# A change to a kernel

A Trainium2 kernel in raw Bass. Each change is traced through the code before it is run; then its result is given, and at the end why.

## The inputs

From the reference program:

~~~python
kernel_name = 'mk_xattn_seq_d1_seqx_r4_1eb0af'
~~~

The reference program's inputs, by name, type and shape:

~~~text
x: float32 [16, 128, 320]
ctx_768: float32 [16, 128, 192]
L0_xattn_Wq: float32 [320, 320]
L0_xattn_Wk: float32 [192, 320]
L0_xattn_Wv: float32 [192, 320]
L0_xattn_Wq_ca: float32 [4, 320]
L0_xattn_Wk_ca: float32 [192, 320]
L0_xattn_Wv_ca: float32 [192, 320]
L0_xattn_Wout: float32 [320, 320]
L0_xattn_b_out: float32 [320]
~~~

## The kernel

This version passes the check below. Parts that the changes do not touch are left out, as marked.

~~~python
from contextlib import ExitStack
import concourse.bass as bass
from concourse import mybir
F32 = mybir.dt.float32
F32R = mybir.dt.float32r
BF16 = mybir.dt.bfloat16
U32 = mybir.dt.uint32
ACT = mybir.ActivationFunctionType
ALU = mybir.AluOpType
AX = mybir.AxisListType
B, S, HID = 16, 128, 320
CAD, T = 192, 4
HEADS = 8
D = HID // HEADS
SCALE = float(D) ** -0.5
KEYS = S - T
PAIRS = B // 2
KC = 3 * D
NC = 3
PAD = KC * NC
HT = HEADS * T
XP = 128
XC = 3
CP = 2
QC = 2 * KC
KL = HID - QC
# ... lines 27 to 30 left out
Q_SLOTS, K_SLOTS = (0, 0, 1), (0, 1, 0)
STACK = 16 * 9
# ... lines 33 to 38 left out
BIAS_ROW = 96
# ... lines 40 to 46 left out
        self.j, self.a, self.b, self.kind = j, a, b, kind
        self.par = b % 2
    def lin(self, per, off=0):
        if self.a == 0:
            return per * self.b + off
        return self.j * (per * self.a) + (per * self.b + off)
    def half(self, per, off=0):
# ... lines 54 to 58 left out
class Ring:
    def __init__(self, prologue, first, mid, last, epilogue):
        self.lists = dict(prologue=prologue, first=first, mid=mid, last=last, epilogue=epilogue)
    def no(self, at, name):
        n = {k: len(v) for k, v in self.lists.items()}
        if at == "prologue":
            k = self.lists["prologue"].index(name)
            return k, k % 2
        if at == "epilogue":
            k = n["prologue"] + n["first"] + (PAIRS - 2) * n["mid"] + n["last"]
            k += self.lists["epilogue"].index(name)
            return k, k % 2
        k = self.lists[at.kind].index(name)
        if at.kind == "first":
            k += n["prologue"]
            return k, k % 2
        k += n["prologue"] + n["first"] - n["mid"]
        return at.lin(n["mid"], k), (n["mid"] * at.b + k) % 2
    def ago(self, at, name):
        if at.kind == "first":
            return self.no("prologue", name)
        mid, back = self.lists["mid"], len(self.lists["mid"]) - self.lists["mid"].index(name)
        assert mid[-back:] == self.lists["first"][-back:]
        start = len(self.lists["prologue"]) + len(self.lists["first"]) - len(mid)
        return at.lin(len(mid), start - back), (len(mid) * at.b + start - back) % 2
LATE_D = [["v2T"], ["VW0", "VW1"], ["VW2", "VW3"], ["CA1"]]
def of_a(end, front):
    return end * ["P3T"] + front * ["QM", "QT01", "MT", "XG", "V0", "V1"]
def of_d(late, end, front):
    return (end * ["hsT0"] + ["PV0"] + late * LATE_D[0] + end * ["out0"]
# ... lines 89 to 97 stand in the diff
    with ExitStack() as stack:
        def sb(name, shape, dt=F32):
            return stack.enter_context(nc.sbuf_tensor(name, shape, dt))
        def ps(name, dt=F32):
            return stack.enter_context(nc.psum_tensor(name, [128, 512], dt))
        def sem(name):
            return stack.enter_context(nc.semaphore(name))
        wq = sb("wq", [XP, XC, QW])
        probsT = wq[:].rearrange("p c n -> p (c n)")[:, 0:HEADS * S].rearrange("p (h n) -> p h n", h=HEADS)
        wqT = sb("wqT", [XP, NC, PAD])
        probs = wqT[:].rearrange("p c n -> p (c n)")[:, 0:HEADS * S].rearrange("p (h n) -> p h n", h=HEADS)
        raw_kv = sb("raw_kv", [XP, 2 * CP * HID])
        wk = raw_kv[:, 0:CP * HID].rearrange("p (c n) -> p c n", c=CP)
        wv = raw_kv[:, CP * HID:].rearrange("p (c n) -> p c n", c=CP)
        hs = raw_kv[:, 0:2 * XC * XP].rearrange("p (b n) -> p b n", b=2)
        by_head = raw_kv[:, 2 * XC * XP:2 * XC * XP + 2 * HEADS * HT] \
            .rearrange("p (b h n) -> p b h n", b=2, h=HEADS)
# ... lines 115 to 121 stand in the diff
        wk_r = sb("wk_r", [XP, 2 * CP - 1, HID], F32R)
        wv_r = sb("wv_r", [XP, 2 * CP - 1, HID], F32R)
# ... lines 124 to 130 stand in the diff
        ca_rest = sb("ca_rest", [S, B * T])
        ca_parts = sb("ca_parts", [S, 2, B * T], BF16)
        ca_stack = sb("ca_stack", [S, B, 4, 32], BF16)
        ca_rows = sb("ca_rows", [128, B, S], BF16)
        ca_now = sb("ca_now", [128, 2, 4, S], BF16)
        ca_less = sb("ca_less", [128, 4, S], BF16)
        k2_blocks = sb("k2_blocks", [KC, NC, B, 3 * T])
        v2_blocks = sb("v2_blocks", [KC, NC, B, HT])
        g_blocks = sb("g_blocks", [KC, NC, B, 3, HT])
        vw_parts = [sb(f"vw_part{i}", [128, B // 4, HID], F32R) for i in range(2)]
        vw_stack = sb("vw_stack", [128, B, HID], F32R)
        x_sb = sb("x_sb", [S, 2, 2, HID])
        x_h = sb("x_h", [KC, NC, 2 * S])
        xT = sb("xT", [XP, XC, 2 * S])
        ctxT = sb("ctxT", [XP, CP, 2 * S])
        xT_r = [sb(f"xT_r{i}", [XP, XC, 2 * S], F32R) for i in range(2)]
        ctxT_r = [sb(f"ctxT_r{i}", [XP, CP, 2 * S], F32R) for i in range(2)]
        q_parts = [sb(f"q_part{i}", [KC, NC, 2 * S], F32R) for i in range(2)]
        k_parts = [sb(f"k_part{i}", [KC, NC, 2 * KEYS], F32R) for i in range(2)]
# ... lines 150 to 155 stand in the diff
        m_parts = sb("m_parts", [S, 2, 2 * HT], BF16)
        m_stack = sb("m_stack", [S, 2, HEADS, 32], BF16)
        m_rows = sb("m_rows", [128, 2, 2, S], BF16)
        neg_max = sb("neg_max", [S, HEADS])
        max_rest = sb("max_rest", [S, HEADS])
        recip = sb("recip", [S, 2, HEADS])
        xg = sb("xg", [S, 2, HEADS, HT + 1])
        hsT_r = [sb(f"hsT_r{i}", [XP, 2, XC, S], F32R) for i in range(2)]
        scores3 = sb("scores3", [S, 2, HT])
# ... lines 165 to 168 left out
        p3 = sb("p3", [S, 2, HT])
        probs3 = sb("probs3", [S, 2, 4, HT], F32R)
        probs3T = sb("probs3T", [128, 2, S], F32R)
        scores = [ps("scores0"), ps("scores1")]
# ... lines 173 to 195 left out
        w_parts = sem("w_parts")
# ... lines 197 to 200 left out
        q_low = sem("q_low")
        k_high = sem("k_high")
        q_stacked = sem("q_stacked")
        k_stacked = sem("k_stacked")
# ... lines 205 to 219 left out
        d_drained = sem("d_drained")
        scored = sem("scored")
# ... lines 222 to 225 left out
        exped = sem("exped")
# ... lines 227 to 238 left out
        def g_out(masked, src, r):
            for c in range(NC):
                heads = 3 if c < 2 else 2
# ... lines 242 to 253 left out
        def unit(at, k):
            return at.lin(4, k)
# ... lines 256 to 264 left out
        def _(sp):
            def load_x(row, par):
                sp.dma_start(x_sb[:, par], x[bass.ds(row, 2)].rearrange("b s h -> s b h")) \
                    .then_inc(loaded_x[par], 16)
# ... lines 269 to 272 left out
            def load_ctx(pair):
                sp.dma_start(ctxT[:].rearrange("p c n -> p (c n)"),
                             ctx_cols[bass.ds(pair, 1)].rearrange("o p n -> (o p) n")) \
                    .then_inc(loaded_ctx, 16)
            def load_xh(pair):
                sp.dma_start(x_h[:].rearrange("p c n -> p (c n)"),
                             x_heads[bass.ds(pair, 1)].rearrange("o p n -> (o p) n")) \
                    .then_inc(loaded_xh, 16)
            def store(b, row):
                sp.dma_start(out[bass.ds(row, 1)].rearrange("b s h -> (b s) h"), out_sb[:, b, :]) \
                    .then_inc(out_free[b], 16)
            def stack_heads(parts, slots, stack_sb, done):
                for slot, part in enumerate(slots):
                    for j in range(3):
                        chunks = NC if j < HEADS - 6 else NC - 1
                        sp.dma_start(
                            stack_sb[D * slot:D * slot + D].bitcast(F32)[:, 3 * j:3 * j + chunks, :]
                                .rearrange("p h n -> p (h n)"),
                            parts[part][D * j:D * j + D].bitcast(F32)[:, 0:chunks, :]
                                .rearrange("p c n -> p (c n)")).then_inc(done, 16)
            load_xT(0)
            sp.dma_start(caQ[:, :], ca_picked).then_inc(loaded_ca, 16)
            load_ctx(0)
            sp.dma_start(caT[:], ca_cols).then_inc(loaded_caT, 16)
            sp.dma_start(wk_ca[:], Wk_ca).then_inc(loaded_wk_ca, 16)
            sp.dma_start(wk[:], Wk).then_inc(loaded_wk, 16)
            sp.dma_start(wv[:], Wv).then_inc(loaded_wv, 16)
            load_xh(0)
            sp.dma_start(wv_ca[:], Wv_ca).then_inc(loaded_wv_ca, 16)
# ... lines 302 to 316 stand in the diff
                return value if isinstance(value, int) else sp.snap(value)
            def body(at):
                more, ahead = at.kind != "last", at.a != 0 or at.b + 2 < PAIRS
                first = at.kind == "first"
                if not first:
                    before = [fixed(at.lin(2, b - 2)) for b in range(2)]
                    out_made = [fixed(RING_D.no(at, f"out{b}")[0] + 1) for b in range(2)]
                    if more:
# ... lines 325 to 331 stand in the diff
                    ctx_done = fixed(at.lin(CTX_SPLIT, 2 * CTX_SPLIT))
                    xg_made = fixed(RING_A.no(at, "XG")[0] + 1)
                if not first:
                    for b in range(2):
                        sp.wait_ge(d_drained, out_made[b])
                        store(b, before[b])
                    if more:
                        load_x(row, 1 - at.par)
                if more and ahead:
                    sp.wait_ge(x_split, x_done)
                    load_xT(pair)
                    sp.wait_ge(ctx_split, ctx_done)
                    load_ctx(pair)
                if more:
                    sp.wait_ge(d_drained, k_made)
                    stack_heads(k_parts, K_SLOTS, k_stack[1 - at.par], k_stacked)
                    sp.wait_ge(q_low, q_made)
                    stack_heads(q_parts, Q_SLOTS, q_stack[1 - at.par], q_stacked)
                if more and ahead:
                    sp.wait_ge(a_filled, xg_made)
                    load_xh(pair)
# ... lines 353 to 358 stand in the diff
                body(At(j, 2, 2, "mid"))
            body(At(0, 0, PAIRS - 3, "mid"))
            body(At(0, 0, PAIRS - 2, "mid"))
            body(At(0, 0, PAIRS - 1, "last"))
            for b in range(2):
                sp.wait_ge(d_drained, RING_D.no("epilogue", f"out{b}")[0] + 1)
                store(b, B - 2 + b)
            for b in range(2):
                sp.wait_ge(out_free[b], 16 * (PAIRS + 1))
        @block.gpsimd
        def _(pool):
# ... lines 370 to 380 left out
            gp.memset(zeros[:], 0.0).then_inc(zeroed, 1)
            gp.memset(xg[:, :, :, HT:HT + 1], 1.0).then_inc(made, 1)
# ... lines 383 to 385 left out
            def split(src, rest, parts, base, done):
                gp.tensor_tensor(parts[:, 0, :], src, zeros[:, 0:2 * HT], ALU.add).then_inc(done, 1)
                pool.wait_ge(done, base + 1)
                gp.tensor_tensor(rest[:, :], src, parts[:, 0, :], ALU.subtract).then_inc(done, 1)
                pool.wait_ge(done, base + 2)
                gp.tensor_tensor(parts[:, 1, :], rest[:, :], zeros[:, 0:2 * HT], ALU.add) \
                    .then_inc(done, 1)
                pool.wait_ge(done, base + 3)
# ... lines 394 to 405 left out
            def stack_m(at):
                base = at.lin(9, 9)
                pool.wait_ge(a_drained, RING_A.no(at, "MT")[0] + 1)
# ... lines 409 to 418 left out
            def low_weight(w, parts, full, n):
                pool.wait_ge(w_high, n)
                gp.tensor_tensor(parts[:, full + 1:], w[:, 0:full], parts[:, 0:full], ALU.subtract) \
                    .then_inc(w_parts, 1)
                pool.wait_ge(w_parts, 2 * n - 1)
                gp.tensor_tensor(parts[64:XP, full], w[64:XP, full], parts[64:XP, full],
                                 ALU.subtract).then_inc(w_parts, 1)
                pool.wait_ge(w_parts, 2 * n)
# ... lines 427 to 433 left out
            def body(at):
# ... lines 435 to 438 left out
                else:
                    pool.wait_ge(d_drained, RING_D.ago(at, "PV3")[0] + 1)
# ... lines 441 to 444 left out
                if at.kind == "first":
                    pool.wait_ge(d_drained, RING_D.no(at, "VW3")[0] + 1)
                    stack_values(gp, 0)
                pool.wait_ge(d_drained, RING_D.no(at, "PV2")[0] + 1)
                twice(0)
                if at.kind == "last":
                    pool.wait_ge(d_drained, RING_D.no(at, "PV3")[0] + 1)
# ... lines 452 to 454 left out
        def _(act):
            def copy(dst, src, scale=1.0):
                return nc.scalar.activation(dst, src, ACT.Copy, scale=scale)
            def piece(at, name):
                n, bank = RING_A.no(at, name)
# ... lines 460 to 462 left out
            act.dma_start(hmask[:].rearrange("p c h t -> p (c h t)"), masks_in) \
                .then_inc(loaded_own, 16)
            act.dma_start(wqT[0:KC], WqT).then_inc(loaded_wqT, 16)
            act.wait_ge(loaded_xT, 16)
            copy(xT_r[0][:], xT[:]).then_inc(x_split, 1)
            act.wait_ge(loaded_wq, 16)
            copy(wq_r[:, 0:XC], wq[:]).then_inc(wq_split, 1)
            act.wait_ge(loaded_ctx, 16)
            copy(ctxT_r[0][:], ctxT[:]).then_inc(ctx_split, 1)
            def high_weight(w, parts, full):
                copy(parts[:, 0:full + 1], w[:]).then_inc(w_high, 1)
            act.wait_ge(loaded_wk, 16)
            high_weight(wk, wk_r, CP - 1)
            def setup(r):
                act.wait_ge(loaded_own, 16)
                act.wait_ge(g_filled, r + 1)
                g_out(copy, scores[1] if r == 0 else turned[1], r) \
                    .then_inc(g0_made if r == 0 else g2_made, 1)
            def front(at, name):
                par = 0 if at == "prologue" else 1 - at.par
                src = piece(at, name)
                if name == "MT":
                    ins = copy(m[:, :].rearrange("k (b n) -> k b n", b=2),
                               src[:, 0:2 * XP].rearrange("k (b n) -> k b n", b=2)[:, :, M_ROW:])
                elif name == "XG":
# ... lines 488 to 507 stand in the diff
                    ins = copy(k_parts[0][:, 0:2, :], bank_d[bank][0:KC, 0:4 * KEYS]
                               .rearrange("p (c n) -> p c n", c=2))
                ins.then_inc(k_high, 1)
            def values(src, par, b):
                copy(v_sb[0:KEYS, par, b, :, 0:D],
                     src[0:KEYS, 0:HID].rearrange("k (h d) -> k h d", h=HEADS)).then_inc(a_drained, 1)
            def values_before(at, b):
                n, bank = RING_A.ago(at, f"V{b}")
                act.wait_ge(a_filled, n + 1)
                values(bank_a[bank], at.par, b)
            def high_x(at):
                act.wait_ge(a_filled, RING_A.ago(at, "QT01")[0] + 1)
                act.wait_ge(loaded_xT, at.lin(16, 32))
                copy(xT_r[0][:], xT[:]).then_inc(x_split, 1)
            def high_ctx(at):
                act.wait_ge(a_filled, RING_A.ago(at, "V1")[0] + 1)
                act.wait_ge(loaded_ctx, at.lin(16, 32))
                copy(ctxT_r[0][:], ctxT[:]).then_inc(ctx_split, 1)
            def high_hidden(at, b):
                if b == 0:
                    n, bank = RING_D.no(at, "hsT0")
                    act.wait_ge(d_filled, n + 1)
                    src = bank_d[bank]
                else:
                    act.wait_ge(hidden_turned, at.lin(1))
                    src = scores[1]
                copy(hsT_r[0][:, b], src[:, 0:XC * S].rearrange("p (c n) -> p c n", c=XC)) \
# ... lines 535 to 541 left out
            def exps(n, keys):
                for half in range(2):
                    act.wait_ge(maxed, n * 2 + (half + 1))
                    for h in range(4 * half, 4 * half + 4):
                        k = h % 4
                        last = nc.scalar.activation(
                            probs[:, h, 0:keys], scores[half][:, k * keys:(k + 1) * keys], ACT.Exp,
                            bias=neg_max[:, h:h + 1])
                    last.then_inc(exped, 1)
            def turned_copy(n, keys):
                for half in range(2):
                    act.wait_ge(turned_full, n * 2 + (half + 1))
                    copy(probsT[0:keys, 4 * half:4 * half + 4, :],
                         turned[half][0:keys, :].rearrange("k (h q) -> k h q", h=4)) \
# ... lines 556 to 569 stand in the diff
            def exps3(at):
                act.wait_ge(less3_made, at.lin(1, 1))
                nc.scalar.activation(exp3[:], less3[:], ACT.Exp, scale=SCALE).then_inc(exp3_made, 1)
            def copy_probs3(at):
                src = piece(at, "P3T")
                copy(probs3T[:, :, :], src[:, 0:2 * S].rearrange("p (b n) -> p b n", b=2)) \
                    .then_inc(a_drained, 1)
            def body(at):
                more, first = at.kind != "last", at.kind == "first"
                if first:
                    exps_turned(unit(at, 0))
                if more:
# ... lines 582 to 585 left out
                if more:
                    high_ctx(at)
                if first:
                    act.wait_ge(loaded_wout, 16)
                    high_weight(wout, wout_r, XC - 1)
                if not first:
                    exps_turned(unit(at, 0))
                if not first:
                    high_hidden(at, 0)
                    copy_probs3(at)
                    high_hidden(at, 1)
                if more:
                    high_keys(at, "KT2")
                exps_turned(unit(at, 1))
                exps(unit(at, 2), KEYS)
                if more:
                    high_keys(at, "KT01")
                    front(at, "QM")
                    front(at, "QT01")
                    front(at, "MT")
                turned_copy(unit(at, 2), KEYS)
                if more:
                    exps3(at)
                exps(unit(at, 3), KEYS)
                if more:
                    front(at, "XG")
                else:
                    exps3(at)
                turned_copy(unit(at, 3), KEYS)
            pairs(act, body)
            for b in range(2):
                act.wait_ge(last_turned, b + 1)
                copy(hsT_r[0][:, b], scores[b][:, 0:XC * S].rearrange("p (c n) -> p c n", c=XC)) \
# ... lines 619 to 622 left out
        def _(dve):
            v = nc.vector
            def copy(dst, src):
                return v.tensor_copy(dst, src)
            def piece(at, name):
                n, bank = RING_D.no(at, name)
# ... lines 629 to 642 left out
            def low_x():
                dve.wait_ge(x_split, 1)
                v.tensor_tensor(xT_r[1][:], xT[:], xT_r[0][:], ALU.subtract).then_inc(x_split, XC)
# ... lines 646 to 676 left out
            def g_heads():
                dve.wait_ge(g_filled, 2)
                for c in range(NC):
                    width = T * (3 if c < 2 else 2)
                    shape = [KC, B, 3, width]
                    last = v.tensor_tensor(
# ... lines 683 to 687 left out
            def pick_first(src):
                for j in range(4):
                    rows = slice(32 * j, 32 * j + 32)
                    copy(ca_now[rows, :, j, :], src[rows].bitcast(BF16)[:, 0:2 * S]
                         .rearrange("p (b q) -> p b q", b=2))
            def pick_ca(row):
                for j in range(4):
                    rows = slice(32 * j, 32 * j + 32)
                    copy(ca_now[rows, :, j, :], ca_rows[rows, bass.ds(row, 2), :])
            def late(at, step):
                for name in LATE_D[step]:
                    src = piece(at, name)
                    if name == "v2T":
                        for c in range(NC):
                            rows = KC if c < NC - 1 else BIAS_ROW
                            ins = v.tensor_tensor(
                                v2_blocks[0:rows, c].rearrange("p b (h t) -> p b h t", h=HEADS),
                                src[0:rows, c * B * T:(c + 1) * B * T]
                                    .rearrange("p (b t) -> p b t", b=B)
                                    .unsqueeze(2).broadcast_to([rows, B, HEADS, T]),
                                hmask[0:rows, c].unsqueeze(1).broadcast_to([rows, B, HEADS, T]),
                                ALU.mult)
                    elif name == "CA1":
                        ins = ca_rows_out(src, 1)
                    else:
                        n = int(name[2])
                        copy(vw_parts[0][:, n, :], src[:, 0:HID]).then_inc(vw_high, 1)
                        dve.wait_ge(vw_high, n + 1)
                        ins = v.tensor_tensor(vw_parts[1][:, n, :], src[:, 0:HID],
                                              vw_parts[0][:, n, :], ALU.subtract)
                    ins.then_inc(d_drained, 1)
            def low_q(at, name):
                n, bank = RING_A.no(at, name)
                dve.wait_ge(a_drained, n + 1)
                c = slice(0, 2) if name == "QT01" else slice(2, 3)
                rows = KC if name == "QT01" else KL
                v.scalar_tensor_tensor(q_parts[1][0:rows, c, :],
                                       bank_a[bank][0:rows, 0:(c.stop - c.start) * 2 * S]
                                       .rearrange("p (c n) -> p c n", n=2 * S), SCALE,
                                       q_parts[0][0:rows, c, :], ALU.mult, ALU.subtract) \
# ... lines 728 to 736 stand in the diff
                                              k_parts[0][:, 0:2, :], ALU.subtract)
                    else:
                        ins = v.tensor_tensor(k_parts[1][0:KL, 2, :], src[0:KL, 0:2 * KEYS],
                                              k_parts[0][0:KL, 2, :], ALU.subtract)
                else:
                    ins = copy(m_rows[:, :, :, :],
                               src[:, 0:2 * S].bitcast(BF16)
                                   .rearrange("p (b g n) -> p b g n", b=2, g=2))
                ins.then_inc(d_drained, 1)
            def maxima(n, keys):
                for half in range(2):
                    dve.wait_ge(scored, n * 2 + (half + 1))
                    v.tensor_reduce(neg_max[:, 4 * half:4 * half + 4],
                                    scores[half][:, 0:4 * keys].rearrange("q (h k) -> q h k", h=4),
                                    AX.X, ALU.max, negate=True).then_inc(maxed, 1)
            def split_max(at, b):
# ... lines 753 to 758 left out
                copy(part[:, :, :, :, 0], whole).then_inc(max_split, 1)
# ... lines 760 to 763 left out
                copy(part[:, :, :, :, 1], rest).then_inc(max_split, 1)
# ... lines 765 to 767 left out
            def place(at, b):
                dve.wait_ge(stack_turned, at.lin(2, b + 1))
                src = scores[0].bitcast(BF16)
                for j in range(4):
                    rows = slice(32 * j, 32 * j + 32)
                    last = copy(ca_less[rows, j, :], src[rows, 0:S])
                last.then_inc(placed, 1)
            def norm(at, k):
                n = unit(at, k)
                if k < 2:
                    src = piece(at, f"PV{k}")[:, 0:HEADS * (HT + 1)] \
                        .rearrange("q (h n) -> q h n", h=HEADS)
                    v.reciprocal(recip[:, k, :], src[:, :, HT]).then_inc(inverted, 1)
                    dve.wait_ge(inverted, n + 1)
                    v.tensor_tensor(by_head[:, k], src[:, :, 0:HT],
                                    recip[:, k, :].unsqueeze(2).broadcast_to([S, HEADS, HT]),
                                    ALU.mult).then_inc(d_drained, 1)
# ... lines 785 to 788 left out
                v.tensor_tensor(hs[:, k - 2, 0:HID].rearrange("q (h d) -> q h d", h=HEADS),
                                src[:, :, 0:D],
                                recip[:, k % 2, :].unsqueeze(2).broadcast_to([S, HEADS, D]),
                                ALU.mult).then_inc(d_drained, 1)
            def over_heads(at, k):
                dve.wait_ge(d_drained, RING_D.no(at, f"PV{k}")[0] + 1)
# ... lines 795 to 804 left out
            def softmax3_end(at):
# ... lines 806 to 810 left out
                v.tensor_tensor(p3[:].rearrange("q b (h t) -> q (b h) t", t=T), exp3[:],
                                sum3[:, 1, :].unsqueeze(2).broadcast_to([S, 2 * HEADS, T]),
                                ALU.mult).then_inc(probs3_made, 1)
                dve.wait_ge(probs3_made, at.lin(3, 1))
                wide = p3[:].unsqueeze(2).broadcast_to([S, 2, 2, HT])
                copy(probs3[:, :, 0:2, :], wide).then_inc(probs3_made, 1)
# ... lines 817 to 819 left out
            def low_hidden(at, b):
                src = piece(at, "hsT0") if b == 0 else scores[1]
                dve.wait_ge(hs_high, at.lin(2, b - 1))
                v.tensor_tensor(hsT_r[1][:, b], src[:, 0:XC * S].rearrange("p (c n) -> p c n", c=XC),
                                hsT_r[0][:, b], ALU.subtract) \
                    .then_inc(d_drained if b == 0 else hidden_low, 1)
# ... lines 826 to 830 left out
            def finish(at, b, par):
# ... lines 832 to 838 left out
                v.tensor_tensor(out_sb[:, b, :], src[:, 0:HID], x_sb[:, par, b, :], ALU.add) \
                    .then_inc(d_drained, 1)
            def stack_m():
                dve.wait_ge(a_drained, RING_A.no("prologue", "MT")[0] + 1)
                copy(m_parts[:, 0, :], m[:, :]).then_inc(m_step, 1)
# ... lines 844 to 847 left out
                copy(m_parts[:, 1, :], m_rest[:, :]).then_inc(m_step, 1)
# ... lines 849 to 851 left out
                for slot, part in enumerate(M_PART):
                    dst = m_stack[:, :, :, T * slot:T * slot + T].rearrange("k b h t -> k (b h) t")
                    if part == 2:
                        v.tensor_tensor(dst, wide[2], wide[1], ALU.subtract).then_inc(m_step, 1)
                    else:
                        copy(dst, wide[part]).then_inc(m_step, 1)
            dve.wait_ge(loaded_ca, 16)
            stack_ca()
            low_wq()
# ... lines 861 to 878 stand in the diff
                if not first:
                    low_hidden(at, 0)
                split_max(at, 1)
                if more:
                    norm(at, 0)
# ... lines 884 to 886 left out
                if not more:
# ... lines 888 to 893 left out
                if more:
                    front(at, "KT2")
                maxima(unit(at, 2), KEYS)
# ... lines 897 to 900 left out
                if more:
                    norm(at, 1)
                    over_heads(at, 1)
                    front(at, "KT01")
                    softmax3_start(at)
                    low_q(at, "QM")
                    low_q(at, "QT01")
# ... lines 908 to 939 left out
        def _(pe):
            mm = nc.tensor.matmul
# ... lines 942 to 946 left out
            def fill_d(at, name):
                n, bank = RING_D.no(at, name)
                if not (isinstance(n, int) and n < 2):
                    pe.wait_ge(d_drained, n - 1)
                return bank_d[bank]
            def got_a(at, name):
                pe.wait_ge(a_drained, RING_A.no(at, name)[0] + 1)
            def got_d(at, name):
                pe.wait_ge(d_drained, RING_D.no(at, name)[0] + 1)
            def turn(dst, src, rows, eye=None):
                return nc.tensor.transpose(dst, src, (ident if eye is None else eye)[0:rows, 0:rows])
            def passes(dst, steps, stationary, moving, first=True, last=True):
                for i, (w, half, c) in enumerate(steps):
                    ins = mm(dst, stationary(w, half, c), moving(w, half, c),
                             start=first and i == 0, stop=last and i == len(steps) - 1)
                return ins
            def setup(name):
                if name == "k2T":
                    project_ca(fill_a("prologue", name), wk_ca, loaded_wk_ca).then_inc(a_filled, 1)
                    return
                r = int(name[1])
                dst = (scores[1], turned[0], turned[1])[r]
                got_a("prologue", "k2T")
                pe.wait_ge(loaded_wqT, 16)
                for c in range(NC):
                    rows, heads = (KC, 3) if c < 2 else (HID - 2 * KC, 2)
                    width = B * heads * T
                    last = mm(dst[0:KC, c * B * 3 * T:c * B * 3 * T + width],
                              wqT[0:rows, c, r * KC:(r + 1) * KC],
                              k2_blocks[0:rows, c, :, 0:heads * T], start=True, stop=True)
                last.then_inc(g_filled, 1)
# ... lines 978 to 986 left out
            def late(at, step):
                for name in LATE_D[step]:
# ... lines 989 to 991 left out
                    elif name[:2] == "VW":
                        pe.wait_ge(loaded_wh, 16)
                        pe.wait_ge(bias_made, 2)
                        got_d(at, "v2T")
                        n = int(name[2])
                        for c in range(NC):
                            rows = KC if c < NC - 1 else BIAS_ROW + 1
                            last = mm(dst[:, 0:HID],
                                      v2_blocks[0:rows, c, 4 * n:4 * n + 4, :]
                                          .rearrange("p b n -> p (b n)"),
                                      wout_heads[0:rows, c, :], start=c == 0, stop=c == NC - 1)
# ... lines 1003 to 1010 left out
            def front(at, name):
                par = 0 if at == "prologue" else 1 - at.par
                split = (lambda per: per) if at == "prologue" else (lambda per: at.lin(per, 2 * per))
                a = name in RING_A.lists["prologue"]
                dst = (fill_a if a else fill_d)(at, name)
                if name in ("QM", "QT01"):
                    if name == "QM":
                        pe.wait_ge(x_split, split(X_SPLIT))
                    for i, q in enumerate((2,) if name == "QM" else (0, 1)):
                        rows = XP if q == 2 else KC
                        last = passes(dst[0:rows, i * 2 * S:(i + 1) * 2 * S], X_PASSES,
# ... lines 1022 to 1028 stand in the diff
                        for r in range(NC):
                            heads = 3 if r < 2 else 2
                            last = mm(dst[:, (HEADS * b + 3 * r) * HT:(HEADS * b + 3 * r + heads) * HT],
                                      x_h[:, r, b * S:(b + 1) * S],
                                      g_blocks[:, r, bass.ds(row + b, 1), 0:heads, :]
                                          .rearrange("p b j n -> p (b j n)"),
# ... lines 1035 to 1041 stand in the diff
                    if name == "KT2":
                        pe.wait_ge(ctx_split, split(CTX_SPLIT))
                    for i, k in enumerate((0, 1) if name == "KT01" else (2,)):
                        rows = KL if k == 2 else KC
                        last = passes(dst[0:rows, i * 2 * KEYS:(i + 1) * 2 * KEYS], C_PASSES,
                                      lambda w, half, c: wk_r[:, w, K_CHUNKS[k]],
                                      lambda w, half, c: ctxT_r[half][:, c, :]
                                      .rearrange("p (b k) -> p b k", b=2)[:, :, 0:KEYS])
                elif name in ("V0", "V1"):
                    b = int(name[1])
                    last = passes(dst[0:KEYS, 0:HID], C_PASSES,
                                  lambda w, half, c: ctxT_r[half][:, c, b * S:b * S + KEYS],
                                  lambda w, half, c: wv_r[:, w, :])
                else:
                    pe.wait_ge(m_step, split(9))
# ... lines 1057 to 1063 left out
            def channel_scores(n, at, b):
                for half in range(2):
                    for k in range(4):
                        last = mm(scores[half][:, k * S:(k + 1) * S],
                                  ca_now[:, b, k, :], m_rows[:, b, half, :],
                                  start=True, stop=True)
                    last.then_inc(scored, 1)
            def turn_stack(at, b):
                pe.wait_ge(max_split, at.lin(8, 4 * b + 4))
                turn(scores[0].bitcast(BF16)[:, 0:S],
                     ca_stack[:, bass.ds(at.lin(2, b), 1)].rearrange("q o j n -> q (o j n)"),
                     S, ident16).then_inc(stack_turned, 1)
            def scores_turned(at, b):
                pe.wait_ge(placed, at.lin(2, b + 1))
                for half in range(2):
# ... lines 1079 to 1089 stand in the diff
                                  q_stack[at.par][:, PLACE[4 * half + k], tok],
                                  k_stack[at.par][:, PLACE[4 * half + k], keys],
                                  start=True, stop=True)
                    last.then_inc(scored, 1)
            def turn_probs(n, keys):
                for half in range(2):
                    pe.wait_ge(exped, n * 2 + (half + 1))
                    for k in range(4):
                        last = turn(turned[half][0:keys, k * S:(k + 1) * S],
                                    probs[:, 4 * half + k, 0:keys], S)
                    last.then_inc(turned_full, 1)
            def weigh(at, k):
                n, b, keys = unit(at, k), k % 2, S if k < 2 else KEYS
                dst = fill_d(at, f"PV{k}")
                for h in range(HEADS):
                    if h % 4 == 0 and k < 2:
                        pe.wait_ge(exped, n * 2 + (h // 4 + 1))
                    elif h % 4 == 0:
                        pe.wait_ge(turned_out, at.lin(4, 2 * b + (h // 4 + 1)))
                    if k < 2:
                        last = mm(dst[:, h * (HT + 1):(h + 1) * (HT + 1)], probsT[:, h, :],
                                  xg[:, b, h, :], start=True, stop=True)
                    else:
                        last = mm(dst[:, h * (D + 1):(h + 1) * (D + 1)], probsT[0:keys, h, :],
                                  v_sb[0:keys, at.par, b, h, :], start=True, stop=True)
                    if k == 3 and h == 2 and at.kind != "last":
# ... lines 1116 to 1129 left out
            def turn_last(b):
                pe.wait_ge(hs_twice, 2 * (PAIRS - 1) + b + 1)
                turn_chunks(scores[b], b).then_inc(last_turned, 1)
# ... lines 1133 to 1139 left out
            def add_probs3(at, b, dst, **group):
# ... lines 1141 to 1150 left out
                return mm(dst[:, 0:HID], probs3T[:, b, :],
                          vw_stack[:, bass.ds(seq, 1), :].rearrange("p g n -> p (g n)"), **group)
            def add_hidden(at, b, dst, first, last):
                if at == "epilogue":
                    pe.wait_ge(last_low, b + 1)
                elif b == 0:
                    got_d(at, "hsT0")
                else:
                    pe.wait_ge(hidden_low, at.lin(1))
                pe.wait_ge(w_parts, 6)
                for i, (w, half, c) in enumerate(X_PASSES):
                    ins = mm(dst[:, 0:HID], hsT_r[half][:, b, c, :], wout_r[:, w, :],
# ... lines 1163 to 1165 left out
                return ins
# ... lines 1167 to 1171 left out
            for _ in range(WARM):
                mm(scores[1][:, :], ca_now[:, 0, 0, :], ca_now[:, 0, :, :].rearrange("p j q -> p (j q)"),
                   start=True, stop=True)
            setup("k2T")
            pe.wait_ge(made, 3)
            pe.wait_ge(wq_split, 3)
            front("prologue", "QM")
# ... lines 1179 to 1202 stand in the diff
            def body(at):
                more, first = at.kind != "last", at.kind == "first"
                scores_turned(at, 0)
                channel_scores(unit(at, 1), at, 1)
                if not first:
                    turn_probs3(at)
# ... lines 1209 to 1218 left out
                if more:
                    front(at, "KT2")
# ... lines 1221 to 1227 left out
                    project(at, 1)
                weigh(at, 1)
                if more:
                    front(at, "KT01")
                    front(at, "QM")
                    front(at, "QT01")
# ... lines 1234 to 1244 stand in the diff
                    got_d(at, "MsT")
                    pe.wait_ge(exped, unit(at, 3) * 2 + 2)
                    channel_scores(unit(at, 4), at.next(), 0)
                turn_probs(unit(at, 3), KEYS)
                if more:
                    if first:
                        late(at, 3)
                    front(at, "V0")
                    front(at, "V1")
# ... lines 1254 to 1265 left out
def kernel(**inputs):
# ... lines 1267 to 1271 left out
    def by_chunks(a, chunks, rows):
        full = np.zeros((chunks * rows,) + a.shape[1:], a.dtype)
# ... lines 1274 to 1291 left out
    for h in range(HEADS):
        rows = slice(h * D, (h + 1) * D)
# ... lines 1294 to 1322 left out
~~~

## The check

Each version is built for the chip and then run in the instruction-level simulator with its race detector on. The run must end, and the outputs must be finite and agree with the reference within bounds. A version can fail by a data race, a semaphore race, a deadlock, NaN or inf, wrong values, a read of memory that it has not written, or a refusal by the build. The simulator fills memory that was never written with NaN and refuses most reads of bytes that still belong to an earlier tile.

## Change 1, to the kernel above

~~~diff
--- before.py
+++ after.py
@@ -89,9 +89,9 @@
             + front * ["KT2"] + late * LATE_D[1] + end * ["out1"] + ["PV1"]
             + front * ["KT01"] + late * LATE_D[2] + front * ["MsT"] + ["PV2"]
             + late * LATE_D[3] + ["PV3"])
-RING_A = Ring(["k2T", "QM", "QT01", "MT", "V0", "V1", "XG"],
+RING_A = Ring(["k2T", "QM", "MT", "QT01", "V0", "V1", "XG"],
               of_a(0, 1), of_a(1, 1), of_a(1, 0), ["P3T"])
-RING_D = Ring(["CA0", "KT2", "MsT", "KT01"],
+RING_D = Ring(["CA0", "MsT", "KT2", "KT01"],
               of_d(1, 0, 1), of_d(0, 1, 1), of_d(0, 1, 0), ["out0", "out1"])
 def attention(nc, x, x_cols, x_heads, ctx_cols, ca_cols, ca_picked, Wq, WqT, Wk, Wv, Wk_ca,
               Wv_ca, Wout, Wout_heads, masks_in, out):
@@ -115,7 +115,8 @@
         wout = sb("wout", [XP, XC, HID])
         out_sb = wout[:].rearrange("p c n -> p (c n)")[:, 0:2 * HID].rearrange("p (b n) -> p b n", b=2)
         started = sb("started", [XP, 2])
-        wk_ca = sb("wk_ca", [CAD // 2, 2, PAD])
+        raw_ca = sb("raw_ca", [XP, 6 * KEYS])
+        wk_ca = raw_ca[0:CAD // 2, 0:2 * PAD].rearrange("p (r n) -> p r n", r=2)
         wv_ca = sb("wv_ca", [CAD // 2, 2, PAD])
         wout_heads = sb("wout_heads", [KC, NC, HID])
         wq_r = sb("wq_r", [XP, 2 * XC - 1, QW], F32R)
@@ -124,7 +125,7 @@
         wout_r = sb("wout_r", [XP, 2 * XC - 1, HID], F32R)
         ident = sb("ident", [128, 128])
         ident16 = sb("ident16", [128, 128], BF16)
-        zeros = sb("zeros", [128, XC * 2 * S])
+        zeros = sb("zeros", [128, 2 * HT])
         hmask = sb("hmask", [KC, NC, HEADS, T])
         caT = sb("caT", [CAD // 2, 2, B * T])
         caQ = sb("caQ", [S, B * T])
@@ -150,6 +151,12 @@
         qm_last = sb("qm_last", [XP, 2 * S])
         q_stack = [sb(f"q_stack{i}", [KC, HEADS, 2 * S], F32R) for i in range(2)]
         k_stack = [sb(f"k_stack{i}", [KC, HEADS, 2 * KEYS], F32R) for i in range(2)]
+        first_q = x_sb[:].rearrange("p a b n -> p (a b n)")[:, 2 * HID:2 * HID + 4 * S] \
+            .rearrange("p (c n) -> p c n", c=2)
+        first_q2 = sb("first_q2", [KL, 2 * S])
+        k_last = sb("k_last", [KL, 2, 2, KEYS])
+        k_blocks = [t[0:KC, 0:6 * KEYS].rearrange("p (c j k) -> p c j k", c=2, j=3)
+                    for t in (wqT[:].rearrange("p c n -> p (c n)"), raw_ca[:])]
         v_sb = sb("v_sb", [S, 2, 2, HEADS, D + 1])
         m = sb("m", [S, 2 * HT])
         m_rest = sb("m_rest", [S, 2 * HT])
@@ -302,15 +309,10 @@
             sp.dma_start(wout[:], Wout).then_inc(loaded_wout, 16)
             sp.dma_start(wout_heads[:], Wout_heads).then_inc(loaded_wh, 16)
             load_x(0, 0)
-            load_x(2, 1)
             sp.wait_ge(x_split, X_SPLIT)
             load_xT(1)
             sp.wait_ge(ctx_split, CTX_SPLIT)
             load_ctx(1)
-            sp.wait_ge(q_low, 2)
-            stack_heads(q_parts, Q_SLOTS, q_stack[0], q_stacked)
-            sp.wait_ge(d_drained, RING_D.no("prologue", "KT01")[0] + 1)
-            stack_heads(k_parts, K_SLOTS, k_stack[0], k_stacked)
             sp.wait_ge(a_filled, RING_A.no("prologue", "XG")[0] + 1)
             load_xh(1)
             def fixed(value):
@@ -325,7 +327,7 @@
                         row = fixed(at.lin(2, 2))
                 if more:
                     k_made = fixed(RING_D.no(at, "KT01")[0] + 1)
-                    q_made = fixed(at.lin(2, 4))
+                    q_made = fixed(at.lin(2, 2))
                 if more and ahead:
                     pair = fixed(at.lin(1, 2))
                     x_done = fixed(at.lin(X_SPLIT, 2 * X_SPLIT))
@@ -353,6 +355,8 @@
                 if first:
                     sp.wait_ge(d_drained, RING_D.no(at, "VW3")[0] + 1)
                     stack_values(sp, 1)
+                    sp.wait_ge(scored, 8)
+                    load_x(2, 1)
             body(At(0, 0, 0, "first"))
             with sp.Fori(0, (PAIRS - 2) // 2 - 1) as j:
                 body(At(j, 2, 1, "mid"))
@@ -488,20 +492,23 @@
                     ins = copy(xg[:, :, :, 0:HT],
                                src.rearrange("k (b h n) -> k b h n", b=2, h=HEADS))
                 else:
-                    if at != "prologue":
-                        act.wait_ge(q_stacked, at.lin(STACK, STACK))
+                    early = at == "prologue"
+                    if not early and at.kind != "first":
+                        act.wait_ge(q_stacked, at.lin(STACK))
+                    high = first_q if early else q_parts[0]
+                    high_last = first_q2[:, :] if early else q_parts[0][0:KL, 2, :]
                     if name == "QT01":
-                        ins = copy(q_parts[0][:, 0:2, :],
+                        ins = copy(high[0:KC, 0:2, :],
                                    src[0:KC, :].rearrange("p (c n) -> p c n", c=2), SCALE)
                     else:
                         copy(qm_last[:, :], src[:, 0:2 * S], SCALE)
-                        ins = copy(q_parts[0][0:KL, 2, :], src[0:KL, 0:2 * S], SCALE)
+                        ins = copy(high_last, src[0:KL, 0:2 * S], SCALE)
                 ins.then_inc(a_drained, 1)
             def high_keys(at, name):
                 n, bank = RING_D.no(at, name)
                 act.wait_ge(d_filled, n + 1)
-                if at != "prologue":
-                    act.wait_ge(k_stacked, at.lin(STACK, STACK))
+                if at.kind != "first":
+                    act.wait_ge(k_stacked, at.lin(STACK))
                 if name == "KT2":
                     ins = copy(k_parts[0][0:KL, 2, :], bank_d[bank][0:KL, 0:2 * KEYS])
                 else:
@@ -556,14 +563,12 @@
                         .then_inc(turned_out, 1)
             act.wait_ge(a_drained, RING_A.no("prologue", "k2T")[0] + 1)
             front("prologue", "QM")
-            front("prologue", "QT01")
-            high_keys("prologue", "KT2")
             front("prologue", "MT")
             setup(0)
-            high_keys("prologue", "KT01")
             act.wait_ge(loaded_wv, 16)
             high_weight(wv, wv_r, CP - 1)
             setup(2)
+            front("prologue", "QT01")
             values(piece("prologue", "V0"), 0, 0)
             values(piece("prologue", "V1"), 0, 1)
             front("prologue", "XG")
@@ -728,9 +733,22 @@
                     .then_inc(q_low, 1)
             def front(at, name):
                 src = piece(at, name)
-                if name in ("KT01", "KT2"):
-                    dve.wait_ge(k_high, (1 if name == "KT2" else 2) if at == "prologue"
-                                else at.lin(2, 3 if name == "KT2" else 4))
+                if at == "prologue" and name == "KT01":
+                    for j in range(3):
+                        for b in range(2):
+                            ins = v.tensor_scalar(
+                                k_blocks[b][:, :, j],
+                                src[0:KC, 0:4 * KEYS]
+                                    .rearrange("p (c b k) -> p b c k", c=2, b=2)[:, b],
+                                hmask[:, 0, j, 0:1], None, ALU.mult)
+                elif at == "prologue" and name == "KT2":
+                    for j in range(2):
+                        ins = v.tensor_scalar(
+                            k_last[:, j],
+                            src[0:KL, 0:2 * KEYS].rearrange("p (b k) -> p b k", b=2),
+                            hmask[0:KL, 0, j, 0:1], None, ALU.mult)
+                elif name in ("KT01", "KT2"):
+                    dve.wait_ge(k_high, at.lin(2, 1 if name == "KT2" else 2))
                     if name == "KT01":
                         ins = v.tensor_tensor(k_parts[1][:, 0:2, :], src[0:KC, 0:4 * KEYS]
                                               .rearrange("p (c n) -> p c n", c=2),
@@ -861,18 +879,16 @@
             low_x()
             dve.wait_ge(loaded_own, 16)
             keys_ca()
-            low_q("prologue", "QM")
             pick_first(piece("prologue", "CA0"))
             ca_rows_out(piece("prologue", "CA0"), 0).then_inc(d_drained, 1)
-            low_q("prologue", "QT01")
-            front("prologue", "KT2")
             stack_m()
             front("prologue", "MsT")
-            front("prologue", "KT01")
             g_heads()
             maxima(0, S)
             split_max(At(0, 0, 0, "first"), 0)
+            front("prologue", "KT2")
             place(At(0, 0, 0, "first"), 0)
+            front("prologue", "KT01")
             def body(at):
                 more, first = at.kind != "last", at.kind == "first"
                 maxima(unit(at, 1), S)
@@ -1022,7 +1038,8 @@
                                       lambda w, half, c: wq_r[:, w, Q_CHUNKS[q]],
                                       lambda w, half, c: xT_r[half][:, c, :])
                 elif name == "XG":
-                    pe.wait_ge(q_low, split(2))
+                    if at != "prologue":
+                        pe.wait_ge(q_low, at.lin(2, 2))
                     row = 0 if at == "prologue" else at.lin(2, 2)
                     pe.wait_ge(loaded_xh, split(16))
                     for b in range(2):
@@ -1035,7 +1052,8 @@
                                       start=True, stop=True)
                 elif name == "MT":
                     got_a(at, "QM")
-                    pe.wait_ge(q_low, 1 if at == "prologue" else at.lin(2, 3))
+                    if at != "prologue":
+                        pe.wait_ge(q_low, at.lin(2, 1))
                     for b in range(2):
                         last = turn(dst[:, b * XP:(b + 1) * XP], qm_last[:, b * S:(b + 1) * S], XP)
                 elif name in ("KT01", "KT2"):
@@ -1079,11 +1097,29 @@
                     mm(turned[half][:, :], m_rows[:, b, half, :],
                        ca_less[:, :, :].rearrange("p j q -> p (j q)"), start=True, stop=True) \
                         .then_inc(turned_full, 1)
+            def first_scores(b):
+                tok = slice(b * S, (b + 1) * S)
+                for half, runs in enumerate((((0, 0, 3), (1, 0, 1)), ((1, 1, 2), (2, 0, 2)))):
+                    col = 0
+                    for c, j, heads in runs:
+                        width, rows = heads * KEYS, KL if c == 2 else KC
+                        keys = k_last[:, :, b] if c == 2 else k_blocks[b][:, c]
+                        last = mm(scores[half][:, col:col + width], first_q2[:, tok] if c == 2 else first_q[0:rows, c, tok],
+                                  keys[:, j:j + heads],
+                                  start=True, stop=True)
+                        col += width
+                    last.then_inc(scored, 1)
             def token_scores(at, b):
+                if at.kind == "first":
+                    if b == 0:
+                        got_a("prologue", "QT01")
+                        got_d("prologue", "KT01")
+                    first_scores(b)
+                    return
                 tok, keys = slice(b * S, (b + 1) * S), slice(b * KEYS, (b + 1) * KEYS)
                 if b == 0:
-                    pe.wait_ge(q_stacked, at.lin(STACK, STACK))
-                    pe.wait_ge(k_stacked, at.lin(STACK, STACK))
+                    pe.wait_ge(q_stacked, at.lin(STACK))
+                    pe.wait_ge(k_stacked, at.lin(STACK))
                 for half in range(2):
                     for k in range(4):
                         last = mm(scores[half][:, k * KEYS:(k + 1) * KEYS],
@@ -1179,24 +1215,23 @@
             pe.wait_ge(ca_split, 4 + len(CA_PART))
             dst = fill_d("prologue", "CA0")
             turn_ca(dst, 0).then_inc(d_filled, 1)
-            front("prologue", "QT01")
             setup("G0")
-            pe.wait_ge(w_parts, 2)
-            front("prologue", "KT2")
             front("prologue", "MT")
             setup("G1")
+            setup("G2")
             pe.wait_ge(made, 6)
             front("prologue", "MsT")
-            front("prologue", "KT01")
-            setup("G2")
+            front("prologue", "QT01")
             got_d("prologue", "MsT")
             pe.wait_ge(g0_made, 1)
             channel_scores(0, At(0, 0, 0, "first"), 0)
+            pe.wait_ge(w_parts, 2)
+            front("prologue", "KT2")
             pe.wait_ge(w_parts, 4)
-            pe.wait_ge(q_low, 2)
             front("prologue", "V0")
             turn_stack(At(0, 0, 0, "first"), 0)
             front("prologue", "V1")
+            front("prologue", "KT01")
             pe.wait_ge(g1_made, 1)
             pe.wait_ge(g2_made, 1)
             front("prologue", "XG")
@@ -1234,11 +1269,10 @@
                     front(at, "MT")
                 turn_probs(unit(at, 2), KEYS)
                 token_scores(at, 1)
-                if more:
-                    front(at, "XG")
                 if first:
                     late(at, 2)
                 if more:
+                    front(at, "XG")
                     front(at, "MsT")
                 weigh(at, 2)
                 if more:
~~~

### Trace

1. The diff, hunk by hunk.
 - Rings: RING_A's prologue swaps MT and QT01; RING_D's moves MsT before KT2.
 - `wk_ca` becomes a view of `raw_ca` [128, 744]; `zeros` shrinks to 64 columns.
 - New: `first_q` (view of `x_sb` parity 1), `first_q2`, `k_last`, `k_blocks` (views of `wqT` and `raw_ca`).
 - SP: prologue `stack_heads` calls and the early `load_x(2, 1)` go; `q_made` drops by 2; `load_x(2, 1)` returns behind `scored` 8.
 - ACT: prologue q goes to `first_q`/`first_q2`; prologue `high_keys` goes; stacked waits drop by one STACK.
 - DVE: prologue KT01/KT2 write masked blocks; `low_q` prologue calls go; order changes.
 - PE: MT/XG waits on `q_low`, new `first_scores`, new prologue order, `late(at, 2)` moved before XG.

2. Ring A. Numbers are k2T 0, QM 1, MT 2, QT01 3, V0 4, V1 5, XG 6. PE fills in the order k2T, QM, MT, QT01, V0, V1, XG. ACT drains QM, MT, QT01, V0, V1, XG. These agree. `ago` for "first" looks up the prologue, so `high_x` waits for QT01's new number. Closed.

3. Ring D. CA0 0, MsT 1, KT2 2, KT01 3. PE fills CA0, MsT, KT2, KT01; DVE drains CA0, MsT, KT2, KT01. `fill_d` for KT2 waits `d_drained` 1 and for KT01 waits 2. Is there a cycle? PE's `turn_stack` needs `split_max`, which DVE runs before its front KT2. DVE's `place` needs `turn_stack`, which PE issues before KT01. No cycle in the printed order.

4. Counts for stacking. The prologue no longer adds to `q_low`, `k_high`, `q_stacked` or `k_stacked`. Pair 0 makes the operands of pair 1: MT waits `at.lin(2, 1)` = 1, XG waits 2, `k_high` waits 1 and 2, `q_made` = 2. At b = 1, `token_scores` waits `at.lin(STACK)` = 144, the first stacking. ACT at b = 1 waits 144 before overwriting the parts. At b = 6 the last pair waits 864, six stackings from pairs 0 to 5. Consistent.

5. `first_q` in `x_sb`. Columns are 640 to 1151 of 1280, inside parity 1. ACT writes them in the prologue; PE waits `got_a("prologue", "QT01")`, which follows QM's drain on the same counter. SP reloads the bytes after `sp.wait_ge(scored, 8)`. Units 0 to 3 give two increments each, so 8 is the last half of `first_scores(1)`, and matmuls finish in program order (the Trainium skill, TensorE page). Closed by that wait.

6. Writers of the key blocks. `wqT` is read by `setup` G0, G1 and G2, all issued on PE before KT01; DVE writes after `piece` for KT01, so those reads are finished. `raw_ca` held `wk_ca`, read by k2T earlier still. KT01 writes all 120 rows and three j for both c and both b. KT2 writes 80 rows for two j. No hole for `first_scores`. Operands are fp32 on both sides, rows match (120 or 80), and each half uses 4·124 = 496 columns, within one bank. The `tensor_scalar` takes one PSUM input and a [P, 1] mask, which is legal.

7. Space. `raw_ca` adds 96 bytes per partition, `zeros` gives back 2816, `first_q2` adds 1024 and `k_last` 1984: about +288. Small. Printed uses of `zeros` take `0:2 * HT` = 64 columns, or the whole tile in the memset; unprinted uses cannot be judged.

8. Reuse of `wqT` by another view. `probs` is also `wqT`, columns 0 to 1023, head h at 128h. `k_blocks[0]` is columns 0 to 743, block (c, j) at 124·(3c + j). `exps(unit(at, 2), KEYS)` writes `probs[:, h, 0:keys]` while the first pair's b = 0 scores have just read `k_blocks[0]`. Is every read done before each write?
 `first_scores(0)` half 0 reads (c 0, j 0 to 2) and (c 1, j 0): columns 0 to 495. Half 1 reads (c 1, j 1 and 2): columns 496 to 743, then `k_last`.
 `exps` half 0 writes heads 0 to 3: columns 0 to 123, 128 to 251, 256 to 379 and 384 to 507.
 Columns 496 to 507 are in both half 1's read and half 0's write, on partitions 0 to 119.

9. What orders them? `exps` half 0 at n = 2 has `act.wait_ge(maxed, n * 2 + (half + 1))`, which is `maxed` 5. DVE raises it after `dve.wait_ge(scored, n * 2 + (half + 1))`, `scored` 5, the end of half 0's matmuls only. Half 1's matmuls raise `scored` 6, which ACT only meets through `maxed` 6, before its own half 1. So the h = 3 write of ACT has no edge from the half-1 read by PE.

10. Could an earlier wait of ACT already cover half 1? Before `exps(unit 2)` ACT runs `high_keys(at, "KT2")` and `exps_turned(unit(at, 1))`. The position of `token_scores(at, 0)` on PE is in lines left out. It overwrites `scores[0]` and its printed first-pair branch has no wait on `placed`; `place(at, 1)` reads `scores[0]`, and the printed wait for that is in `scores_turned(at, 1)`. A safe order therefore puts `scores_turned(at, 1)` ahead of `token_scores(at, 0)`, so the products that ACT's unit 1 needs precede the token scores and tell it nothing about half 1. KT2 is needed by ACT earlier still. If the token scores came ahead of `scores_turned(at, 1)`, they would collide with `place` on `scores[0]`. No covering edge is found.

11. Does the older form share this? There PE read `q_stack` and `k_stack`, separate buffers, so `probs` could be written by halves. The second sequence uses `raw_ca`, which `probs` does not touch, so b = 1 is clean. In later pairs the stacks are read again. The overlap belongs to pair 0, b = 0 alone.

12. Would it hurt the values? Half 1 is queued straight behind half 0 on PE, while ACT must wait for a DVE reduction and then write three heads before h = 3. The read probably wins in time, so numbers may be right. The race detector looks for ordering, and engines synchronise only through semaphores (the Trainium skill, architecture overview), so the lack of an edge is what counts.

13. Remaining places. Moving `late(at, 2)` before XG on PE changes no ring-D order: VW2 and VW3 still precede MsT. `load_x(2, 1)` still precedes pair 1's use and targets parity 1. Nothing there fails.

14. Forecast. Ring numbers, counts, shapes and space close. The one fault found is ACT's half-0 exponentials for unit 2 writing columns 496 to 507 of `wqT` while PE's half-1 first scores may still read the keys of head 4 there. It rests on printed waits and holds on every schedule: a data race in SBUF is expected. The residual doubt is a wait hidden in left-out lines.

Verdict before the run: it fails with a data race (chance of passing: 9 in 100).

### Result

The version failed with a data race.

~~~text
RaceCondition: Single-core race (core 0)
WRITE(wqT) without proper synchronization with prior op READ(wqT) which is PE instruction #158, but this WRITE is only synchronized with PE instructions through #157.
Prior Instruction I-1985 :  PE Matmult out=[dt.float32@scores1_set:[[512, 128], [1, 248]]] in=[dt.float32@wqT_set+496:[[1080, 120], [1, 248]], dt.float32@x_sb_set+896:[[1280, 120], [1, 128]]] start_tensor_calc=True stop_tensor_calc=True tile_size=(128, 128) tile_position=(0, 0) 
Current Instruction I-598 : ACT Activation out=[dt.float32@wqT_set+384:[[1080, 128], [1, 124]]] in=[dt.float32@scores0_set+372:[[512, 128], [1, 124]], dt.float32@neg_max_set+3:[[8, 128], [1, 1]], 1, 0] func=ActivationFunctionType.Exp  update:S[exped]++1
~~~

## Trying a fix

Steps 8 and 9 found it. The message's read starts at wqT column 496 for 248 columns, PE #158 into scores1. Its write is ACT's h = 3 `Exp`, columns 384 to 507, ordered only through #157. Moving the block up at least 12 columns separates them.

~~~diff
--- before.py
+++ after.py
@@ -157,5 +157,5 @@
         k_last = sb("k_last", [KL, 2, 2, KEYS])
         k_blocks = [t[0:KC, 0:6 * KEYS].rearrange("p (c j k) -> p c j k", c=2, j=3)
-                    for t in (wqT[:].rearrange("p c n -> p (c n)"), raw_ca[:])]
+                    for t in (wqT[:].rearrange("p c n -> p (c n)")[:, 16:], raw_ca[:])]
         v_sb = sb("v_sb", [S, 2, 2, HEADS, D + 1])
         m = sb("m", [S, 2 * HT])
~~~

The first half now reads columns 16 to 511 and the second 512 to 759, while ACT's first four heads end at 507. Heads 4 to 7 start at 512, and their writes wait for `maxed` 6, hence `scored` 6, after all reads of `k_blocks[0]`. The block ends inside 1080 columns, with no new memory or count. The KT01 bank, mask and later units are unaffected. The risk is a second fault hidden behind this one, in left-out waits of the first pair. Chance of passing: 84 in 100.

The patched version passed the check.

The pass confirms that reads from column 512 on stay clear of ACT's first four heads. The patch cures the fault: it removes the shared bytes, adds no wait and keeps the overlap of ACT's first half with PE's second. It costs no memory: the block takes columns 744 to 759 of `wqT` in place of columns 0 to 15. `k_blocks[1]` needs no such move, as `probs` never touches `raw_ca`. The run proves no hunk singly, and the patched version was not run on a chip.

## Why change 1 failed

The rule is that a wait covers only what came before the increment it counts: a wait that rests on the first half's matmuls says nothing of the matmul queued behind them. The Trainium skill's architecture overview makes unsynchronised access to the same memory a real hazard. Before the change the token scores read separate stacks, so writing `probs` by halves was safe. A chip is exposed to overwritten keys of head 4, though timing may hide it.

The trace in hindsight. The forecast was right. Steps 8 and 9 decided it and hold.

Step 4 is false in "At b = 6 the last pair waits 864, six stackings from pairs 0 to 5". `PAIRS` is 8 and the last body is `At(0, 0, PAIRS - 1, "last")`, so b = 7, the wait is 7 · 144 = 1008, and seven stackings come from pairs 0 to 6. The counts still balance.

Step 10 inferred the place of `token_scores(at, 0)` from left-out lines; the message settles that no earlier edge covers the read. Step 12's timing is a guess that no run tested. The patched version changes no wait and passes, so the shared columns were the whole conflict.

To carry over. When a change places a matmul operand in a buffer that another view overwrites half by half, compare the column ranges of each half's read and write. Check that the writer's wait covers the last half that still reads the shared columns, or place the operand so that no column is shared.
